# Layer-normed cross-attention with residual, followed by a top-two mixture-of-experts layer

A Trainium2 kernel in raw Bass, and a series of changes to it. Each change is traced through the code, then its result is given.

The kernel normalises `x`, projects queries and keys, splits each into three bf16 parts and stacks six part pairs per head into `q_stack` and `k_stack`, so that one bf16 matmul gives scores of nearly fp32 precision. A first pass of `max_unit` calls finds each row's maximum. Its negative is appended as three more rows of `q_stack`, against rows of ones in `k_stack`, before `score_pair`, the ACT exponential and `weighted_values`. After the output projection and residual, a second layer norm feeds the router, the top-two weights `comb`, and a loop over all experts that adds into `x_sb`. Each engine has a `Lane` holding its program and one completion semaphore. Tokens of (semaphore, count) passed to `wait` order engines and DMAs, and `step` makes an engine wait for its own instruction.

## The inputs

The reference program's inputs, by name, type and shape:

~~~text
x: float32 [2, 512, 256]
ctx_1024: float32 [2, 1024, 256]
L0_xattn_Wq: float32 [16, 256, 16]
L0_xattn_bq: float32 [16, 16]
L0_xattn_Wk: float32 [16, 256, 16]
L0_xattn_bk: float32 [16, 16]
L0_xattn_Wv: float32 [16, 256, 16]
L0_xattn_bv: float32 [16, 16]
L0_xattn_Wo: float32 [256, 256]
L0_xattn_bo: float32 [256]
L0_ffn_router_w: float32 [8, 256]
L0_ffn_w_fc: float32 [8, 256, 1024]
L0_ffn_b_fc: float32 [8, 1024]
L0_ffn_w_proj: float32 [8, 1024, 256]
L0_ffn_b_proj: float32 [8, 256]
~~~

## The kernel

This version passes the check below.

~~~python
from contextlib import ExitStack
import numpy as np
import concourse.bass as bass
from concourse import mybir
F32 = mybir.dt.float32
BF16 = mybir.dt.bfloat16
U32 = mybir.dt.uint32
ALU = mybir.AluOpType
ACT = mybir.ActivationFunctionType
AX_X = mybir.AxisListType.X
P = 128
BANK = 512
EPS = 1e-5
PART_PAIRS = [(0, 0), (0, 1), (0, 2), (1, 0), (1, 1), (2, 0)]
class Lane:
    def __init__(self, sem):
        self.sem = sem
        self.count = 0
        self.program = []
        self.passed = {}
    def do(self, fn):
        self.program.append(fn)
    def done(self, fn):
        self.count += 1
        self.program.append(lambda e: fn(e).then_inc(self.sem, 1))
        return (self.sem, self.count)
    def dma(self, fn, sem):
        sem.count += 16
        self.program.append(lambda e: fn(e).then_inc(sem.sem, 16))
        return (sem.sem, sem.count)
    def wait(self, *tokens):
        for sem, value in tokens:
            if self.passed.get(id(sem), 0) < value:
                self.passed[id(sem)] = value
                self.program.append(lambda e, s=sem, v=value: e.wait_ge(s, v))
    def step(self, fn):
        token = self.done(fn)
        self.wait(token)
        return token
    def emit(self, engine):
        for fn in self.program:
            fn(engine)
class DmaCount:
    def __init__(self, sem):
        self.sem = sem
        self.count = 0
def xattn_moe_block(nc, x, ctx_t, wq, bq, wk, bk, wv, bv, wo, bo, router_t, w_fc, b_fc, w_proj, b_proj, out):
    N, E = x.shape
    T = ctx_t.shape[1]
    B = 2
    S, TB = N // B, T // B
    H, D = 16, 16
    NE, _, HID = w_fc.shape
    EC = E // P
    NT = N // P
    TT = T // P
    ST = S // P
    KT = TB // P
    HG = 4
    NG = H // HG
    HPM = P // D
    NPART = 3
    STACK = D * len(PART_PAIRS)
    HC = HID // P
    SCALE = 1.0 / np.sqrt(D)
    ctx = ExitStack()
    with ctx:
        def sb(name, shape, dt=F32):
            return ctx.enter_context(nc.sbuf_tensor(name, shape, dt))
        def sem(name):
            return ctx.enter_context(nc.semaphore(name))
        x_sb = sb("x_sb", [P, NT, E])
        xn = sb("xn", [P, NT, E])
        xT = sb("xT", [P, EC, N])
        ctx_p = sb("ctx_p", [P, EC * T])
        ctxT = ctx_p[:, :].rearrange("p (c t) -> p c t", c=EC)
        prob = ctx_p[:, :].rearrange("p (r h s) -> p r h s", r=2, h=HG)
        wq_sb, wk_sb, wv_sb, wo_sb = (sb(n, [P, EC, E]) for n in ("wq_sb", "wk_sb", "wv_sb", "wo_sb"))
        bq_sb, bk_sb = sb("bq_sb", [P, EC]), sb("bk_sb", [P, EC])
        bv_sb, bo_sb = sb("bv_sb", [P, E]), sb("bo_sb", [P, E])
        k_stack = sb("k_stack", [P, B, H, TB], BF16)
        q_stack = sb("q_stack", [P, H, N], BF16)
        v_ones = sb("v_ones", [P, TT, H, 2 * D])
        parts = sb("parts", [P, 2, NPART, 1024], BF16)
        rest = sb("rest", [P, 2, 1024])
        ident = sb("ident", [P, P])
        ident_b = sb("ident_b", [P, P], BF16)
        eps_sb = sb("eps_sb", [P, 1])
        stats = sb("stats", [P, NT, 6])
        mv = sb("mv", [P, NT, 2])
        rstd = sb("rstd", [P, NT])
        mx_half = sb("mx_half", [P, 2, HG * ST, 2])
        neg_f = sb("neg_f", [P, 2, HG * ST])
        neg_p = sb("neg_p", [P, ST, NPART, HG], BF16)
        negT = sb("negT", [NPART * HG, 2, S], BF16)
        oT = sb("oT", [P, S])
        rsum = sb("rsum", [P, ST * HG])
        k0 = k_stack[:, 0, :, :].rearrange("p h t -> p (h t)").bitcast(F32)
        half = EC * HID
        w_fc_sb = [k0[:, r * 2 * half:r * 2 * half + half].rearrange("p (c h) -> p c h", c=EC) for r in range(2)]
        w_pr_sb = [k0[:, r * 2 * half + half:(r + 1) * 2 * half].rearrange("p (c n) -> p c n", c=HC) for r in range(2)]
        vflat = v_ones[:, :, :, :].rearrange("p t h d -> p (t h d)")
        hidT = [vflat[:, r * HC * S:(r + 1) * HC * S].rearrange("p (c s) -> p c s", c=HC) for r in range(2)]
        b_fc_sb = sb("b_fc_sb", [P, NE, HC])
        b_pr_sb = sb("b_pr_sb", [NE, E])
        router_sb = sb("router_sb", [P, EC, NE])
        logit = sb("logit", [P, NT, NE])
        gate = sb("gate", [P, NT, NE])
        red = sb("red", [P, NT])
        top8 = sb("top8", [P, NT, 8])
        idx8 = sb("idx8", [P, NT, 8], U32)
        idxf = sb("idxf", [P, NT, 2])
        iota_e = sb("iota_e", [P, NE])
        hot = sb("hot", [P, 2, NT, NE])
        comb = sb("comb", [P, NT, NE])
        combT = rest[0:NE, 0, :]
        ps = ctx.enter_context(nc.psum_tensor("ps", [P, 8, BANK], F32))
        ST_BANKS, MAX_BANKS, O_BANK, MISC = 0, 4, 6, 7
        pe, dve, act, pool, sp = (Lane(sem("s_" + n)) for n in ("pe", "dve", "act", "pool", "sp"))
        def dsem(name):
            return DmaCount(sem(name))
        d_x, d_wk, d_wq, d_wv, d_misc, d_out = (dsem(n) for n in ("d_x", "d_wk", "d_wq", "d_wv", "d_misc", "d_out"))
        d_ctx = [dsem(f"d_ctx{b}") for b in range(B)]
        cv = ctx_t.rearrange("(c p) t -> p c t", p=P)
        def w2(w):
            return w.rearrange("(c p) n -> p c n", p=P)
        got_wk = [sp.dma(lambda e: e.dma_start(wk_sb[:, :, :], w2(wk)), d_wk),
                  sp.dma(lambda e: e.dma_start(bk_sb[:, :], bk), d_wk)][-1]
        got_ctx = [sp.dma(lambda e: e.dma_start(ctxT[:, :, 0:TB], cv[:, :, 0:TB]), d_ctx[0])]
        got_x = act.dma(lambda e: e.dma_start(x_sb[:, :, :], x.rearrange("(i p) e -> p i e", p=P)), d_x)
        got_wq = [act.dma(lambda e: e.dma_start(wq_sb[:, :, :], w2(wq)), d_wq),
                  act.dma(lambda e: e.dma_start(bq_sb[:, :], bq), d_wq)][-1]
        got_ctx.append(sp.dma(lambda e: e.dma_start(ctxT[:, :, TB:T], cv[:, :, TB:T]), d_ctx[1]))
        got_wv = sp.dma(lambda e: e.dma_start(wv_sb[:, :, :], w2(wv)), d_wv)
        for dst, src in ((wo_sb[:, :, :], w2(wo)),
                         (bv_sb[:, :], bv.partition_broadcast(P)), (bo_sb[:, :], bo.partition_broadcast(P)),
                         (router_sb[:, :, :], w2(router_t)), (b_pr_sb[:, :], b_proj),
                         (b_fc_sb[:, :, :], b_fc)):
            got_misc = sp.dma(lambda e, d=dst, s=src: e.dma_start(d, s), d_misc)
        pool.step(lambda e: e.memset(eps_sb[:, :], EPS))
        for m in (ident, ident_b):
            pool.step(lambda e, m=m: e.memset(m[:, :], 0.0))
            made_ident = pool.step(lambda e, m=m: e.affine_select(
                out=m[:, :], in_=m[:, :], compare_op=ALU.not_equal, fill=1.0, base=0,
                pattern=[[-1, P]], channel_multiplier=1))
        pair_of_ones = float(np.array([0x3F803F80], np.uint32).view(np.float32)[0])
        made_key_ones = pool.step(lambda e: e.memset(
            k_stack[STACK:STACK + NPART, :, :, :].rearrange("p b h t -> p (b h t)").bitcast(F32), pair_of_ones))
        made_v_ones = pool.step(lambda e: e.memset(v_ones[:, :, :, D:2 * D], 1.0))
        for k in range(NE):
            made_consts = pool.step(lambda e, k=k: e.memset(iota_e[:, k:k + 1], float(k)))
        def layernorm(src, ready):
            for i in range(NT):
                dve.wait(*ready[i])
                dve.step(lambda e, i=i: e.bn_stats(stats[:, i, :], src[:, i, :]))
                last = dve.done(lambda e, i=i: e.bn_aggr(mv[:, i, :], stats[:, i, :]))
            act.wait(last, made_ident)
            std = act.done(lambda e: e.activation(rstd[:, :], mv[:, :, 1], ACT.Sqrt, bias=eps_sb[:, :]))
            dve.wait(std)
            dve.step(lambda e: e.reciprocal(rstd[:, :], rstd[:, :]))
            return [dve.done(lambda e, i=i: e.tensor_scalar(
                xn[:, i, :], src[:, i, :], mv[:, i, 0:1], rstd[:, i:i + 1], ALU.subtract, ALU.mult))
                for i in range(NT)]
        normed = layernorm(x_sb, [[got_x]] * NT)
        def transpose_rows(src, dst, ready, banks, free):
            made = []
            for n in range(N // BANK):
                for c in range(EC):
                    bank = banks[(n * EC + c) % len(banks)]
                    pe.wait(*free.get(bank, []), made_ident)
                    for j in range(BANK // P):
                        i = n * (BANK // P) + j
                        pe.wait(ready[i])
                        last = pe.done(lambda e, bank=bank, j=j, i=i, c=c: e.transpose(
                            ps[:, bank, j * P:(j + 1) * P], src[:, i, c * P:(c + 1) * P], ident[:, :]))
                    eng = act if c else dve
                    eng.wait(last)
                    if c:
                        t = act.done(lambda e, bank=bank, n=n, c=c: e.activation(
                            dst[:, c, n * BANK:(n + 1) * BANK], ps[:, bank, :], ACT.Copy))
                    else:
                        t = dve.done(lambda e, bank=bank, n=n, c=c: e.tensor_copy(
                            dst[:, c, n * BANK:(n + 1) * BANK], ps[:, bank, :]))
                    free[bank] = [t]
                    made.append(t)
            return made
        free = {}
        d_parts = [dsem("d_parts0"), dsem("d_parts1")]
        parts_read = [None, None]
        blocks = 0
        def project(w, bias, src, cols, m, ready, stack_rows, which):
            nonlocal blocks
            r = blocks % 2
            b0 = 2 * r
            blocks += 1
            pe.wait(*ready, *free.get(b0, []), *free.get(b0 + 1, []))
            for n in range(2):
                for c in range(EC):
                    last = pe.done(lambda e, n=n, c=c: e.matmul(
                        ps[:, b0 + n, :], w[:, c, m * P:(m + 1) * P],
                        src[:, c, cols + n * BANK:cols + (n + 1) * BANK], start=c == 0, stop=c == EC - 1))
            block = ps[:, b0:b0 + 2, :].rearrange("p a b -> p (a b)")
            act.wait(last)
            if parts_read[r]:
                act.wait(parts_read[r])
            p1 = act.done(lambda e: e.activation(parts[:, r, 0, :], block, ACT.Identity, bias=bias[:, m:m + 1]))
            dve.wait(p1)
            left = dve.step(lambda e: e.scalar_tensor_tensor(
                rest[:, r, :], block, bias[:, m:m + 1], parts[:, r, 0, :], ALU.add, ALU.subtract))
            free[b0] = free[b0 + 1] = [left]
            act.wait(left)
            p2 = act.done(lambda e: e.activation(parts[:, r, 1, :], rest[:, r, :], ACT.Copy))
            dve.wait(p2)
            p3 = dve.done(lambda e: e.tensor_tensor(
                parts[:, r, 2, :], rest[:, r, :], parts[:, r, 1, :], ALU.subtract))
            sp.wait(p1, p2, p3)
            for hh in range(HPM):
                for g, pair in enumerate(PART_PAIRS):
                    t = sp.dma(lambda e, hh=hh, g=g, part=pair[which]: e.dma_start(
                        stack_rows(g, m * HPM + hh), parts[D * hh:D * (hh + 1), r, part, :]), d_parts[r])
            parts_read[r] = t
            return t
        k_ready, q_ready = {}, {}
        def k_block(b, m):
            k_ready[b, m] = project(wk_sb, bk_sb, ctxT, b * TB, m, [got_wk, got_ctx[b]],
                                    lambda g, h: k_stack[D * g:D * (g + 1), b, h, :], 1)
        def q_block(m):
            q_ready[m] = project(wq_sb, bq_sb, xT, 0, m, [got_wq] + xT_made,
                                 lambda g, h: q_stack[D * g:D * (g + 1), h, :], 0)
        act.wait(got_wk)
        k_block(0, 0)
        xT_made = transpose_rows(xn, xT, normed, [4, 5, 6, 7], free)
        act.wait(got_wq)
        q_block(0)
        k_block(0, 1)
        q_block(1)
        k_block(1, 0)
        k_block(1, 1)
        pe.wait(got_wv)
        for t in range(TT):
            bank = 6 + t % 2
            pe.wait(*free.get(bank, []))
            for c in range(EC):
                last = pe.done(lambda e, t=t, c=c, bank=bank: e.matmul(
                    ps[:, bank, 0:E], ctxT[:, c, t * P:(t + 1) * P], wv_sb[:, c, :], start=c == 0, stop=c == EC - 1))
            act.wait(last)
            v_made = act.done(lambda e, t=t, bank=bank: e.activation(
                v_ones[:, t, :, 0:D], ps[:, bank, 0:E].rearrange("p (h d) -> p h d", h=H), ACT.Copy))
            free[bank] = [v_made]
        groups = B * NG
        units = [(g, hh, i, n) for g in range(groups) for hh in range(HG) for i in range(ST) for n in range(TB // BANK)]
        per_group = len(units) // groups
        per_step = per_group // KT
        LEAD = per_group + per_group // 2
        emitted = 0
        max_read = [free.get(MAX_BANKS, []), free.get(MAX_BANKS + 1, [])]
        neg_made, negT_ready = {}, {}
        d_neg = [dsem("d_neg0"), dsem("d_neg1")]
        misc_read = free.get(MISC, [])
        def heads(g):
            return [HG * (g % NG) + hh for hh in range(HG)]
        def max_unit():
            nonlocal emitted
            g, hh, i, n = units[emitted]
            b, h = g // NG, heads(g)[hh]
            s = emitted % 2
            bank = MAX_BANKS + s
            pe.wait(k_ready[b, h // HPM], q_ready[h // HPM], *max_read[s])
            q0 = b * S + i * P
            made = pe.done(lambda e: e.matmul(ps[:, bank, :], q_stack[0:STACK, h, q0:q0 + P],
                                              k_stack[0:STACK, b, h, n * BANK:(n + 1) * BANK], start=True, stop=True))
            dve.wait(made)
            t = dve.done(lambda e: e.tensor_reduce(mx_half[:, g % 2, hh * ST + i, n:n + 1], ps[:, bank, :],
                                                   AX_X, ALU.max))
            max_read[s] = [t]
            emitted += 1
            if emitted % per_group == 0:
                negate(g, t)
        def negate(g, last_max):
            r = g % 2
            nf = neg_f[:, r, :]
            dve.wait(last_max)
            dve.step(lambda e: e.tensor_reduce(nf, mx_half[:, r, :, :], AX_X, ALU.max, negate=True))
            if g >= 1:
                dve.wait(neg_transposed[g - 1])
            for part in range(NPART):
                view = neg_p[:, :, part, :].rearrange("p i h -> p h i")
                src = nf.rearrange("p (h i) -> p h i", h=HG)
                t = dve.step(lambda e, v=view, s=src: e.tensor_copy(v, s))
                if part < NPART - 1:
                    dve.step(lambda e, v=view, s=src: e.tensor_tensor(s, s, v, ALU.subtract))
            neg_made[g] = t
        neg_transposed = {}
        def spread_max(g):
            nonlocal misc_read
            r = g % 2
            bankT = ps[0:NPART * HG, MISC, 0:S // 2].bitcast(BF16)
            pe.wait(neg_made[g], made_ident, *misc_read)
            for i in range(ST):
                t = pe.done(lambda e, i=i: e.transpose(
                    bankT[:, i * P:(i + 1) * P], neg_p[:, i, :, :].rearrange("p a h -> p (a h)"), ident_b[:, :]))
            neg_transposed[g] = t
            act.wait(t)
            if g >= 2:
                act.wait(negT_ready[g - 2])
            moved = act.done(lambda e: e.activation(negT[:, r, :], bankT, ACT.Copy))
            misc_read = [moved]
            sp.wait(moved)
            b = g // NG
            for hh, h in enumerate(heads(g)):
                negT_ready[g] = sp.dma(lambda e, hh=hh, h=h: e.dma_start(
                    q_stack[STACK:STACK + NPART, h, b * S:(b + 1) * S], negT[hh:NPART * HG:HG, r, :]), d_neg[r])
        exp_done = {}
        pv_done = {}
        st_read = [free.get(0, []) + free.get(1, []), free.get(2, []) + free.get(3, [])]
        def score_pair(g, j, u):
            b = g // NG
            step = g * KT + j
            pe.wait(made_key_ones, negT_ready[g], *st_read[u])
            for a in range(2):
                h = heads(g)[2 * u + a]
                made = pe.done(lambda e, a=a, h=h: e.matmul(
                    ps[:, ST_BANKS + 2 * u + a, :], k_stack[0:STACK + NPART, b, h, j * P:(j + 1) * P],
                    q_stack[0:STACK + NPART, h, b * S:(b + 1) * S], start=True, stop=True))
            act.wait(made)
            if step >= 2:
                act.wait(pv_done[step - 2])
            t = act.done(lambda e: e.activation(
                prob[:, step % 2, 2 * u:2 * u + 2, :], ps[:, ST_BANKS + 2 * u:ST_BANKS + 2 * u + 2, :],
                ACT.Exp, scale=float(SCALE)))
            st_read[u] = [t]
            exp_done[step, u] = t
        o_read = free.get(O_BANK, [])
        def weighted_values(step):
            nonlocal o_read
            g, j = step // KT, step % KT
            b = g // NG
            pe.wait(v_made, made_v_ones, exp_done[step, 0], exp_done[step, 1])
            if j == 0:
                pe.wait(*o_read)
            for hh, h in enumerate(heads(g)):
                t = pe.done(lambda e, hh=hh, h=h: e.matmul(
                    ps[2 * D * hh:2 * D * (hh + 1), O_BANK, :], v_ones[:, b * KT + j, h, :],
                    prob[:, step % 2, hh, :], start=j == 0, stop=j == KT - 1))
            pv_done[step] = t
            if j == KT - 1:
                act.wait(t)
                if g >= 1:
                    act.wait(oT_read[g - 1])
                o_moved[g] = act.done(lambda e: e.activation(oT[:, :], ps[:, O_BANK, :], ACT.Copy))
                o_read = [o_moved[g]]
        oT_read, o_moved, attn_made = {}, {}, {}
        def normalise(g):
            nonlocal misc_read
            b = g // NG
            pe.wait(o_moved[g], *misc_read)
            for i in range(ST):
                t = pe.done(lambda e, i=i: e.transpose(
                    ps[:, MISC, i * P:(i + 1) * P], oT[:, i * P:(i + 1) * P], ident[:, :]))
            oT_read[g] = t
            rows = ps[:, MISC, :].rearrange("p (i h d) -> p i h d", i=ST, h=HG)
            h0 = HG * (g % NG) * D
            dst = xn[:, b * ST:(b + 1) * ST, h0:h0 + HG * D].rearrange("p i (h d) -> p i h d", h=HG)
            rs = rsum[:, :].rearrange("p (i h) -> p i h", i=ST)
            dve.wait(t)
            dve.step(lambda e: e.reciprocal(rs, rows[:, :, :, D]))
            for i in range(ST):
                a = dve.done(lambda e, i=i: e.tensor_tensor(
                    dst[:, i, :, :], rows[:, i, :, 0:D],
                    rs[:, i, :].unsqueeze(2).to_broadcast([P, HG, D]), ALU.mult))
            attn_made[g] = a
            misc_read = [a]
        for _ in range(LEAD):
            max_unit()
            if emitted == per_group + 4:
                spread_max(0)
        for step in range(groups * KT):
            g, j = step // KT, step % KT
            score_pair(g, j, 0)
            for k in range(per_step):
                if k == per_step // 2:
                    score_pair(g, j, 1)
                if emitted < len(units):
                    max_unit()
            if step >= 1:
                weighted_values(step - 1)
            if j == 2 and g >= 1:
                normalise(g - 1)
            if j == 5 and g + 1 < groups:
                spread_max(g + 1)
        weighted_values(groups * KT - 1)
        normalise(groups - 1)
        pool.wait(got_misc, got_x, normed[-1])
        x_bo = None
        for i in range(NT):
            x_bo = pool.step(lambda e, i=i: e.tensor_tensor(x_sb[:, i, :], x_sb[:, i, :], bo_sb[:, :], ALU.add))
        dve.wait(attn_made[groups - 1], got_misc)
        attn_bv = [dve.done(lambda e, i=i: e.tensor_tensor(xn[:, i, :], xn[:, i, :], bv_sb[:, :], ALU.add))
                   for i in range(NT)]
        free = {ST_BANKS: st_read[0], ST_BANKS + 1: st_read[0], ST_BANKS + 2: st_read[1], ST_BANKS + 3: st_read[1],
                MAX_BANKS: max_read[0], MAX_BANKS + 1: max_read[1], O_BANK: o_read, MISC: misc_read}
        attnT_made = transpose_rows(xn, xT, attn_bv, [0, 1, 2, 3], free)
        x1_made = []
        for i in range(NT):
            bank = 4 + i % 4
            pe.wait(*free[bank], *attnT_made)
            for c in range(EC):
                last = pe.done(lambda e, i=i, c=c, bank=bank: e.matmul(
                    ps[:, bank, 0:E], xT[:, c, i * P:(i + 1) * P], wo_sb[:, c, :], start=c == 0, stop=c == EC - 1))
            dve.wait(last, x_bo)
            t = dve.done(lambda e, i=i, bank=bank: e.tensor_tensor(
                x_sb[:, i, :], ps[:, bank, 0:E], x_sb[:, i, :], ALU.add))
            free[bank] = [t]
            x1_made.append(t)
        h2_made = layernorm(x_sb, [[t] for t in x1_made])
        h2T_made = transpose_rows(xn, xT, h2_made, [0, 1, 2, 3], free)
        pe.wait(*h2T_made, *free[4], got_misc)
        for i in range(NT):
            for c in range(EC):
                last = pe.done(lambda e, i=i, c=c: e.matmul(
                    ps[:, 4, i * NE:(i + 1) * NE], xT[:, c, i * P:(i + 1) * P], router_sb[:, c, :],
                    start=c == 0, stop=c == EC - 1))
        lg = ps[:, 4, 0:NT * NE].rearrange("p (i e) -> p i e", i=NT)
        def over_experts(t):
            return t.unsqueeze(2).to_broadcast([P, NT, NE])
        dve.wait(last, made_consts)
        dve.step(lambda e: e.tensor_reduce(red[:, :], lg, AX_X, ALU.max))
        t = dve.step(lambda e: e.tensor_tensor(logit[:, :, :], lg, over_experts(red[:, :]), ALU.subtract))
        free[4] = [t]
        act.wait(t)
        t = act.done(lambda e: e.activation(gate[:, :, :], logit[:, :, :], ACT.Exp))
        dve.wait(t)
        dve.step(lambda e: e.tensor_reduce(red[:, :], gate[:, :, :], AX_X, ALU.add))
        dve.step(lambda e: e.reciprocal(red[:, :], red[:, :]))
        dve.step(lambda e: e.tensor_tensor(gate[:, :, :], gate[:, :, :], over_experts(red[:, :]), ALU.mult))
        for i in range(NT):
            dve.step(lambda e, i=i: e.max(top8[:, i, :], gate[:, i, :]))
            dve.step(lambda e, i=i: e.max_index(idx8[:, i, :], top8[:, i, :], gate[:, i, :]))
        dve.step(lambda e: e.tensor_copy(idxf[:, :, :], idx8[:, :, 0:2]))
        dve.step(lambda e: e.tensor_tensor(red[:, :], top8[:, :, 0], top8[:, :, 1], ALU.add))
        dve.step(lambda e: e.reciprocal(red[:, :], red[:, :]))
        dve.step(lambda e: e.tensor_tensor(top8[:, :, 0:2], top8[:, :, 0:2],
                                           red[:, :].unsqueeze(2).to_broadcast([P, NT, 2]), ALU.mult))
        for a in range(2):
            dve.step(lambda e, a=a: e.tensor_tensor(hot[:, a, :, :], iota_e[:, :].unsqueeze(1).to_broadcast([P, NT, NE]),
                                                    over_experts(idxf[:, :, a]), ALU.is_equal))
            dve.step(lambda e, a=a: e.tensor_tensor(hot[:, a, :, :], hot[:, a, :, :],
                                                    over_experts(top8[:, :, a]), ALU.mult))
        comb_made = dve.step(lambda e: e.tensor_tensor(comb[:, :, :], hot[:, 0, :, :], hot[:, 1, :, :], ALU.add))
        for n in range(2):
            bank = 5 + n
            pe.wait(comb_made, *free[bank])
            for j in range(4):
                last = pe.done(lambda e, j=j, n=n, bank=bank: e.transpose(
                    ps[0:NE, bank, j * P:(j + 1) * P], comb[:, 4 * n + j, :], ident[:, :]))
            act.wait(last)
            t = act.done(lambda e, n=n, bank=bank: e.activation(
                combT[:, n * BANK:(n + 1) * BANK], ps[0:NE, bank, :], ACT.Copy))
            free[bank] = [t]
            pe.wait(t)
        y_made = [None] * NT
        for i in range(NT):
            bank = 4 + i % 4
            pe.wait(*free[bank])
            last = pe.done(lambda e, i=i, bank=bank: e.matmul(
                ps[:, bank, 0:E], combT[:, i * P:(i + 1) * P], b_pr_sb[:, :], start=True, stop=True))
            dve.wait(last)
            y_made[i] = dve.done(lambda e, i=i, bank=bank: e.tensor_tensor(
                x_sb[:, i, :], ps[:, bank, 0:E], x_sb[:, i, :], ALU.add))
            free[bank] = [y_made[i]]
        d_w = [dsem("d_w0"), dsem("d_w1")]
        w_used = {}
        k0_free = pv_done[NG * KT - 1]
        hid_read = {0: pv_done[groups * KT - 1], 1: pv_done[groups * KT - 1]}
        turn = 0
        for x_ in range(NE):
            r = x_ % 2
            if x_ >= 2:
                sp.wait(w_used[x_ - 2])
            else:
                sp.wait(k0_free)
            sp.dma(lambda e, x_=x_, r=r: e.dma_start(w_fc_sb[r], w_fc[x_].rearrange("(c p) h -> p c h", p=P)), d_w[r])
            w_got = sp.dma(lambda e, x_=x_, r=r: e.dma_start(
                w_pr_sb[r], w_proj[x_].rearrange("(c p) n -> p c n", p=P)), d_w[r])
            for n in range(N // BANK):
                hb = turn % 2
                turn += 1
                for c2 in range(HC):
                    bank = c2 % 4
                    pe.wait(w_got, *free[bank])
                    for c in range(EC):
                        last = pe.done(lambda e, r=r, c=c, c2=c2, n=n, bank=bank: e.matmul(
                            ps[:, bank, :], w_fc_sb[r][:, c, c2 * P:(c2 + 1) * P],
                            xT[:, c, n * BANK:(n + 1) * BANK], start=c == 0, stop=c == EC - 1))
                    act.wait(last, hid_read[hb])
                    t = act.done(lambda e, x_=x_, c2=c2, hb=hb, bank=bank: e.activation(
                        hidT[hb][:, c2, :], ps[:, bank, :], ACT.Gelu_apprx_tanh, bias=b_fc_sb[:, x_, c2:c2 + 1]))
                    free[bank] = [t]
                hid_made = t
                for j in range(BANK // P):
                    i = n * (BANK // P) + j
                    bank = 4 + j
                    pe.wait(hid_made, *free[bank])
                    for c2 in range(HC):
                        last = pe.done(lambda e, r=r, c2=c2, j=j, hb=hb, bank=bank: e.matmul(
                            ps[:, bank, 0:E], hidT[hb][:, c2, j * P:(j + 1) * P], w_pr_sb[r][:, c2, :],
                            start=c2 == 0, stop=c2 == HC - 1))
                    dve.wait(last, y_made[i])
                    y_made[i] = dve.done(lambda e, i=i, x_=x_, bank=bank: e.scalar_tensor_tensor(
                        x_sb[:, i, :], ps[:, bank, 0:E], comb[:, i, x_:x_ + 1], x_sb[:, i, :], ALU.mult, ALU.add))
                    free[bank] = [y_made[i]]
                hid_read[hb] = last
            w_used[x_] = last
        for i in range(NT):
            sp.wait(y_made[i])
            all_out = sp.dma(lambda e, i=i: e.dma_start(out[i * P:(i + 1) * P, :], x_sb[:, i, :]), d_out)
        sp.wait(all_out)
        block = ctx.enter_context(nc.Block())
        block.sync(lambda e: sp.emit(e))
        block.gpsimd(lambda e: pool.emit(e))
        block.scalar(lambda e: act.emit(e))
        block.vector(lambda e: dve.emit(e))
        block.tensor(lambda e: pe.emit(e))
def kernel(x, ctx_1024, L0_xattn_Wq, L0_xattn_bq, L0_xattn_Wk, L0_xattn_bk, L0_xattn_Wv, L0_xattn_bv,
           L0_xattn_Wo, L0_xattn_bo, L0_ffn_router_w, L0_ffn_w_fc, L0_ffn_b_fc, L0_ffn_w_proj, L0_ffn_b_proj):
    import concourse.bacc as bacc
    from concourse.bass_utils import run_bass_kernel_spmd
    def columns(w):
        w = np.asarray(w)
        return w.transpose(1, 0, 2).reshape(w.shape[1], -1)
    x = np.asarray(x)
    b_fc = np.asarray(L0_ffn_b_fc)
    arrays = {
        "x": x.reshape(-1, x.shape[-1]),
        "ctx_t": np.asarray(ctx_1024).reshape(-1, x.shape[-1]).T,
        "wq": columns(L0_xattn_Wq), "bq": np.asarray(L0_xattn_bq).reshape(-1, P).T,
        "wk": columns(L0_xattn_Wk), "bk": np.asarray(L0_xattn_bk).reshape(-1, P).T,
        "wv": columns(L0_xattn_Wv), "bv": np.asarray(L0_xattn_bv).reshape(-1),
        "wo": np.asarray(L0_xattn_Wo), "bo": np.asarray(L0_xattn_bo),
        "router_t": np.asarray(L0_ffn_router_w).T,
        "w_fc": np.asarray(L0_ffn_w_fc),
        "b_fc": b_fc.reshape(b_fc.shape[0], -1, P).transpose(2, 0, 1),
        "w_proj": np.asarray(L0_ffn_w_proj), "b_proj": np.asarray(L0_ffn_b_proj),
    }
    arrays = {f"in_{k}": np.ascontiguousarray(v) for k, v in arrays.items()}
    nc = bacc.Bacc("TRN2", target_bir_lowering=False, num_devices=1)
    ins = [nc.dram_tensor(k, v.shape, mybir.dt.from_np(v.dtype), kind="ExternalInput").ap() for k, v in arrays.items()]
    out = nc.dram_tensor("out_y", arrays["in_x"].shape, F32, kind="ExternalOutput").ap()
    xattn_moe_block(nc, *ins, out)
    r = run_bass_kernel_spmd(nc, [arrays], core_ids=[0])
    return r.results[0]["out_y"].reshape(x.shape)
~~~

## The check

Each version is built for the chip and then run in the instruction-level simulator with its race detector on. The run must end, and the outputs must be finite and agree with the reference within bounds. A version can fail by a data race (a PSUM bank conflict among them), a semaphore race, a deadlock, NaN or inf, wrong values, a read of memory that it has not written, or a refusal by the build. The simulator fills memory that was never written with NaN and refuses most reads of bytes that still belong to an earlier tile.

## Change 1, to the kernel above

~~~diff
--- before.py
+++ after.py
@@ -186,9 +186,12 @@
             return made
         free = {}
         d_parts = [dsem("d_parts0"), dsem("d_parts1")]
+        d_stack = [dsem(f"d_stack{n}") for n in range(EC * (B + 1))]
+        part_rows = [nc.dram_tensor(f"part_rows{n}", [NPART, P, 1024], BF16, kind="Internal").ap()
+                     for n in range(EC * (B + 1))]
         parts_read = [None, None]
         blocks = 0
-        def project(w, bias, src, cols, m, ready, stack_rows, which):
+        def project(w, bias, src, cols, m, ready, stack):
             nonlocal blocks
             r = blocks % 2
             b0 = 2 * r
@@ -214,19 +217,27 @@
             p3 = dve.done(lambda e: e.tensor_tensor(
                 parts[:, r, 2, :], rest[:, r, :], parts[:, r, 1, :], ALU.subtract))
             sp.wait(p1, p2, p3)
-            for hh in range(HPM):
-                for g, pair in enumerate(PART_PAIRS):
-                    t = sp.dma(lambda e, hh=hh, g=g, part=pair[which]: e.dma_start(
-                        stack_rows(g, m * HPM + hh), parts[D * hh:D * (hh + 1), r, part, :]), d_parts[r])
-            parts_read[r] = t
-            return t
+            slot = blocks - 1
+            kept = sp.dma(lambda e: e.dma_start(
+                part_rows[slot].rearrange("a (d h) t -> (d h) a t", d=D), parts[:, r, :, :]), d_parts[r])
+            parts_read[r] = kept
+            sp.wait(kept)
+            return stack(part_rows[slot].rearrange("a (d h) t -> (a d) h t", d=D), m)
         k_ready, q_ready = {}, {}
+        def fill(dst, src, rows, first, m):
+            n = src.shape[0] if rows is None else rows.stop - rows.start
+            return sp.dma(lambda e: e.dma_start(
+                dst[first:first + n, m * HPM:(m + 1) * HPM, :], src if rows is None else src[rows]), d_stack[blocks - 1])
+        def stack_keys(b):
+            return lambda src, m: [fill(k_stack[:, b, :, :], src, slice(0, D * n), D * first, m)
+                                   for first, n in ((0, 3), (3, 2), (5, 1))][-1]
+        def stack_queries(src, m):
+            return [fill(q_stack, src, slice(D * part, D * (part + 1)), D * g, m)
+                    for g, (part, _) in enumerate(PART_PAIRS)][-1]
         def k_block(b, m):
-            k_ready[b, m] = project(wk_sb, bk_sb, ctxT, b * TB, m, [got_wk, got_ctx[b]],
-                                    lambda g, h: k_stack[D * g:D * (g + 1), b, h, :], 1)
+            k_ready[b, m] = project(wk_sb, bk_sb, ctxT, b * TB, m, [got_wk, got_ctx[b]], stack_keys(b))
         def q_block(m):
-            q_ready[m] = project(wq_sb, bq_sb, xT, 0, m, [got_wq] + xT_made,
-                                 lambda g, h: q_stack[D * g:D * (g + 1), h, :], 0)
+            q_ready[m] = project(wq_sb, bq_sb, xT, 0, m, [got_wq] + xT_made, stack_queries)
         act.wait(got_wk)
         k_block(0, 0)
         xT_made = transpose_rows(xn, xT, normed, [4, 5, 6, 7], free)
@@ -530,11 +541,14 @@
         return w.transpose(1, 0, 2).reshape(w.shape[1], -1)
     x = np.asarray(x)
     b_fc = np.asarray(L0_ffn_b_fc)
+    def by_dim(w):
+        w = np.asarray(w)
+        return w.reshape(2, 8, -1, w.shape[-1]).transpose(2, 0, 3, 1)
     arrays = {
         "x": x.reshape(-1, x.shape[-1]),
         "ctx_t": np.asarray(ctx_1024).reshape(-1, x.shape[-1]).T,
-        "wq": columns(L0_xattn_Wq), "bq": np.asarray(L0_xattn_bq).reshape(-1, P).T,
-        "wk": columns(L0_xattn_Wk), "bk": np.asarray(L0_xattn_bk).reshape(-1, P).T,
+        "wq": by_dim(L0_xattn_Wq).reshape(x.shape[-1], -1), "bq": by_dim(L0_xattn_bq).reshape(2, P).T,
+        "wk": by_dim(L0_xattn_Wk).reshape(x.shape[-1], -1), "bk": by_dim(L0_xattn_bk).reshape(2, P).T,
         "wv": columns(L0_xattn_Wv), "bv": np.asarray(L0_xattn_bv).reshape(-1),
         "wo": np.asarray(L0_xattn_Wo), "bo": np.asarray(L0_xattn_bo),
         "router_t": np.asarray(L0_ffn_router_w).T,
~~~

The change routes projected parts through DRAM tensors `part_rows`, fills `k_stack` and `q_stack` with fewer, larger DMAs, and reorders the query and key weights and biases on the host. Two things are to be checked: whether the `by_dim` column order matches the `(d h)` split and the `PART_PAIRS` row order, and whether `kept` and the `d_stack` tokens order each write before its readers.

`by_dim` reshapes 16 heads to `(2, 8, -1, w.shape[-1])` and transposes by `(2, 0, 3, 1)`, so column 128·m + 8·d + h holds dim d of head 8·m + h. A block of `project` takes 128 such columns, putting that value on partition 8·d + h of `parts`, which is the `(d h)` split with `d=D`. The biases pass through the same function. Viewed as `(a d) h t`, a slot has 48 rows, part a starting at 16·a. `stack_keys` copies rows 0–47 to 0, 0–31 to 48 and 0–15 to 80: parts 0,1,2,0,1,0. `stack_queries` copies parts 0,0,0,1,1,2. These are the two members of `PART_PAIRS`, so layouts agree.

`kept` is one DMA of 16 increments, and `sp.wait(kept)` stands before the DMAs that read the slot. `parts_read[r] = kept` holds ACT off `parts`, and DVE waits for `p1`. Six projections use six `d_stack` semaphores; a key block ends at 3·16 = 48, a query block at 6·16 = 96. Both are full counts, and `max_unit` makes PE wait for them before reading the stacks.

Verdict: it passes the check.

Result: the version passed the check.

## Change 2, to the kernel above

~~~diff
--- before.py
+++ after.py
@@ -154,7 +154,7 @@
                 dve.wait(*ready[i])
                 dve.step(lambda e, i=i: e.bn_stats(stats[:, i, :], src[:, i, :]))
                 last = dve.done(lambda e, i=i: e.bn_aggr(mv[:, i, :], stats[:, i, :]))
-            act.wait(last, made_ident)
+            act.wait(last, made_consts)
             std = act.done(lambda e: e.activation(rstd[:, :], mv[:, :, 1], ACT.Sqrt, bias=eps_sb[:, :]))
             dve.wait(std)
             dve.step(lambda e: e.reciprocal(rstd[:, :], rstd[:, :]))
@@ -213,7 +213,7 @@
             dve.wait(p2)
             p3 = dve.done(lambda e: e.tensor_tensor(
                 parts[:, r, 2, :], rest[:, r, :], parts[:, r, 1, :], ALU.subtract))
-            sp.wait(p1, p2, p3)
+            sp.wait(p1, p2, p3, made_key_ones)
             for hh in range(HPM):
                 for g, pair in enumerate(PART_PAIRS):
                     t = sp.dma(lambda e, hh=hh, g=g, part=pair[which]: e.dma_start(
@@ -237,6 +237,7 @@
         k_block(1, 0)
         k_block(1, 1)
         pe.wait(got_wv)
+        act.wait(made_consts)
         for t in range(TT):
             bank = 6 + t % 2
             pe.wait(*free.get(bank, []))
@@ -316,7 +317,7 @@
         def score_pair(g, j, u):
             b = g // NG
             step = g * KT + j
-            pe.wait(made_key_ones, negT_ready[g], *st_read[u])
+            pe.wait(negT_ready[g], *st_read[u])
             for a in range(2):
                 h = heads(g)[2 * u + a]
                 made = pe.done(lambda e, a=a, h=h: e.matmul(
@@ -335,7 +336,7 @@
             nonlocal o_read
             g, j = step // KT, step % KT
             b = g // NG
-            pe.wait(v_made, made_v_ones, exp_done[step, 0], exp_done[step, 1])
+            pe.wait(v_made, exp_done[step, 0], exp_done[step, 1])
             if j == 0:
                 pe.wait(*o_read)
             for hh, h in enumerate(heads(g)):
@@ -382,6 +383,8 @@
                     score_pair(g, j, 1)
                 if emitted < len(units):
                     max_unit()
+            if emitted == len(units) and per_step // 2 > per_step:
+                pass
             if step >= 1:
                 weighted_values(step - 1)
             if j == 2 and g >= 1:
@@ -393,7 +396,7 @@
         pool.wait(got_misc, got_x, normed[-1])
         x_bo = None
         for i in range(NT):
-            x_bo = pool.step(lambda e, i=i: e.tensor_tensor(x_sb[:, i, :], x_sb[:, i, :], bo_sb[:, :], ALU.add))
+            x_bo = pool.done(lambda e, i=i: e.tensor_tensor(x_sb[:, i, :], x_sb[:, i, :], bo_sb[:, :], ALU.add))
         dve.wait(attn_made[groups - 1], got_misc)
         attn_bv = [dve.done(lambda e, i=i: e.tensor_tensor(xn[:, i, :], xn[:, i, :], bv_sb[:, :], ALU.add))
                    for i in range(NT)]
~~~

The change moves waits on the Pool memsets from PE to SP and ACT, and issues the `x_bo` adds with `done` instead of `step`. Two things are to be checked: whether the memsets of `k_stack` and `v_ones` are ordered before PE's reads through `negT_ready` and `v_made`, and whether the last `x_bo` token covers all the Pool adds into `x_sb`.

Pool's memsets use `step`, so each ends before the next begins. `made_ident` is count 5, `made_key_ones` 6, `made_v_ones` 7, and `made_consts` lies after the `iota_e` memsets. ACT waits for `made_consts` in the first `layernorm`, ahead of every later ACT instruction, and Pool needs nothing from ACT to get there. `moved` is such an ACT instruction; `sp.wait(moved)` precedes the DMA behind `negT_ready[g]`, and PE waits for that before reading rows 96–98 of `k_stack`. `v_made` is also an ACT token after that wait, and PE waits for it before reading `v_ones`. Both memsets are ordered.

The eight adds of `x_bo` touch separate slices `x_sb[:, i, :]`, each reading and writing the same partitions. The Trainium skill's "GPSIMD Engine Reference" says consecutive Pool instructions are no barrier between cores, but no add reads another's output. Each adds one to `s_pool`, all earlier increments having been waited for, so the last value needs all eight completions. `dve.wait(last, x_bo)` covers them. The added `if` emits nothing.

Verdict: it passes the check.

Result: the version passed the check.

## Change 3, on top of change 1

~~~diff
--- before.py
+++ after.py
@@ -547,8 +547,8 @@
     arrays = {
         "x": x.reshape(-1, x.shape[-1]),
         "ctx_t": np.asarray(ctx_1024).reshape(-1, x.shape[-1]).T,
-        "wq": by_dim(L0_xattn_Wq).reshape(x.shape[-1], -1), "bq": by_dim(L0_xattn_bq).reshape(2, P).T,
-        "wk": by_dim(L0_xattn_Wk).reshape(x.shape[-1], -1), "bk": by_dim(L0_xattn_bk).reshape(2, P).T,
+        "wq": columns(L0_xattn_Wq), "bq": np.asarray(L0_xattn_bq).reshape(-1, P).T,
+        "wk": columns(L0_xattn_Wk), "bk": np.asarray(L0_xattn_bk).reshape(-1, P).T,
         "wv": columns(L0_xattn_Wv), "bv": np.asarray(L0_xattn_bv).reshape(-1),
         "wo": np.asarray(L0_xattn_Wo), "bo": np.asarray(L0_xattn_bo),
         "router_t": np.asarray(L0_ffn_router_w).T,
~~~

The change returns the host layout of `wq`, `wk`, `bq` and `bk` to `columns` and the plain bias reshape, leaving the `part_rows` path in the kernel as it was. Two things are to be checked: whether the partition order of `parts` agrees with the `(d h)` split of `part_rows`, and whether each head index in `k_stack` and `q_stack` names the same head as in `v_ones`.

`columns` puts dim d of head h in column 16·h + d, so within block m partition p of `parts` holds local head p // 16 and dim p % 16. The plain bias reshape follows the same order, so each projected value is right where it stands. The kernel still splits those 128 rows as `(d h)` with `d=D`, reading partition p as dim p // 8 of head p % 8. Slot h therefore gathers partitions h, h + 8, …, h + 120. Partition h + 8·k belongs to head k // 2, so the slot holds dims h and h + 8 of all eight heads in the block.

`v_ones[:, t, h, :]` is still filled from `wv` in `columns` order, where index h is head h alone. In `score_pair`, slot h of `k_stack` and `q_stack` mixes eight heads in the same way on both sides, giving a score that sums two dims from each instead of sixteen dims of one.

The maximum and exponential use these mixed scores, and `weighted_values` applies them to the values of head h. The waits are intact; the attention output is numerically wrong.

Verdict: it gives wrong values.

Result: the version gave wrong values.

~~~text
output 0 (2, 512, 256): relative error 2.823e-01 (under 2e-2 is asked for); farthest at (1, 482, 53): -2.209221839904785 for 0.4575141668319702
~~~

## Change 4, to the kernel above

~~~diff
--- before.py
+++ after.py
@@ -393,7 +393,7 @@
         pool.wait(got_misc, got_x, normed[-1])
         x_bo = None
         for i in range(NT):
-            x_bo = pool.step(lambda e, i=i: e.tensor_tensor(x_sb[:, i, :], x_sb[:, i, :], bo_sb[:, :], ALU.add))
+            x_bo = pool.done(lambda e, i=i: e.tensor_tensor(x_sb[:, i, :], x_sb[:, i, :], bo_sb[:, :], ALU.add))
         dve.wait(attn_made[groups - 1], got_misc)
         attn_bv = [dve.done(lambda e, i=i: e.tensor_tensor(xn[:, i, :], xn[:, i, :], bv_sb[:, :], ALU.add))
                    for i in range(NT)]
@@ -533,8 +533,8 @@
     arrays = {
         "x": x.reshape(-1, x.shape[-1]),
         "ctx_t": np.asarray(ctx_1024).reshape(-1, x.shape[-1]).T,
-        "wq": columns(L0_xattn_Wq), "bq": np.asarray(L0_xattn_bq).reshape(-1, P).T,
-        "wk": columns(L0_xattn_Wk), "bk": np.asarray(L0_xattn_bk).reshape(-1, P).T,
+        "wq": columns(L0_xattn_Wq), "bq": np.asarray(L0_xattn_bq).reshape(-1),
+        "wk": columns(L0_xattn_Wk), "bk": np.asarray(L0_xattn_bk).reshape(-1),
         "wv": columns(L0_xattn_Wv), "bv": np.asarray(L0_xattn_bv).reshape(-1),
         "wo": np.asarray(L0_xattn_Wo), "bo": np.asarray(L0_xattn_bo),
         "router_t": np.asarray(L0_ffn_router_w).T,
~~~

The change issues the `x_bo` adds with `done` instead of `step`, and passes `bq` and `bk` from the host as flat vectors rather than `[P, EC]` arrays. Two things are to be checked: whether the DMAs into `bq_sb` and `bk_sb` accept that source shape and place each bias at its partition and column, and whether the last `x_bo` token covers every Pool add.

`bq_sb` is `[P, EC]`, 128 partitions by two columns, and the DMA `e.dma_start(bq_sb[:, :], bq)` now has a flat source of 256. Both sides name 256 elements, paired in order, so partition p, column c receives element 2·p + c. `project` adds `bias[:, m:m + 1]` to block m, whose partition p is weight column 128·m + p. It therefore needs element 128·c + p in column c. The two agree only at p = 0, c = 0 and p = 127, c = 1; the other 254 entries hold another element's bias. The same happens to `bk_sb`.

A wrong key bias adds one constant per query to all its scores, which the softmax cancels. A wrong query bias adds its product with each key, which differs from key to key and changes the weights that `weighted_values` uses.

The Pool adds touch separate slices of `x_sb`, and the last count of `s_pool` is reached only after all eight increments, so `dve.wait(last, x_bo)` covers them. The misplaced query bias makes the output numerically wrong.

Verdict: it gives wrong values.

Result: the version gave wrong values.

~~~text
output 0 (2, 512, 256): relative error 3.489e-02 (under 2e-2 is asked for); farthest at (1, 403, 198): -2.350553512573242 for -0.9281252026557922
~~~

## Change 5, on top of change 2

~~~diff
--- before.py
+++ after.py
@@ -213,7 +213,7 @@
             dve.wait(p2)
             p3 = dve.done(lambda e: e.tensor_tensor(
                 parts[:, r, 2, :], rest[:, r, :], parts[:, r, 1, :], ALU.subtract))
-            sp.wait(p1, p2, p3, made_key_ones)
+            sp.wait(p1, p2, p3)
             for hh in range(HPM):
                 for g, pair in enumerate(PART_PAIRS):
                     t = sp.dma(lambda e, hh=hh, g=g, part=pair[which]: e.dma_start(
@@ -383,8 +383,6 @@
                     score_pair(g, j, 1)
                 if emitted < len(units):
                     max_unit()
-            if emitted == len(units) and per_step // 2 > per_step:
-                pass
             if step >= 1:
                 weighted_values(step - 1)
             if j == 2 and g >= 1:
@@ -396,7 +394,7 @@
         pool.wait(got_misc, got_x, normed[-1])
         x_bo = None
         for i in range(NT):
-            x_bo = pool.done(lambda e, i=i: e.tensor_tensor(x_sb[:, i, :], x_sb[:, i, :], bo_sb[:, :], ALU.add))
+            x_bo = pool.step(lambda e, i=i: e.tensor_tensor(x_sb[:, i, :], x_sb[:, i, :], bo_sb[:, :], ALU.add))
         dve.wait(attn_made[groups - 1], got_misc)
         attn_bv = [dve.done(lambda e, i=i: e.tensor_tensor(xn[:, i, :], xn[:, i, :], bv_sb[:, :], ALU.add))
                    for i in range(NT)]
~~~

The change removes `made_key_ones` from the SP wait in `project`, deletes the `if` holding only `pass`, and returns the `x_bo` adds to `step`. Two things are to be checked: whether the `k_stack` ones memset is ordered before the `score_pair` matmuls through ACT's `made_consts` wait, `p1` and `negT_ready`, and whether the `v_ones` memset is ordered before `weighted_values` through `v_made`.

The memset of `k_stack[STACK:STACK + NPART, :, :, :]` is Pool's sixth `step`, and each `step` waits for its own completion, so `made_consts`, taken after the `iota_e` memsets, implies it. ACT waits for `made_consts` in the first `layernorm`, before `p1` of any projection and before `moved`. `sp.wait(moved)` precedes the DMA whose token is `negT_ready[g]`, and `score_pair` has `pe.wait(negT_ready[g], *st_read[u])`. PE therefore reads rows 96–98 after the ones are written. The DMAs that SP now issues without its own Pool wait write `k_stack` rows 0–95, and `max_unit` reads only `0:STACK`, so neither meets those rows early.

`v_ones` columns 16–31 are written by Pool's seventh `step`, also before `made_consts`. ACT's copies into columns 0–15 follow its wait, the last of them gives `v_made`, and `weighted_values` waits for `v_made` before its matmuls. With `step`, each `x_bo` add completes before the next, so the last token covers all eight. The deleted `if` held only `pass`.

Verdict: it passes the check.

Result: the version passed the check.
